# A change to a kernel

A Trainium2 kernel in raw Bass. Each change is traced through the code before it is run; then its result is given, and at the end why.

## The inputs

The reference program's inputs, by name, type and shape:

~~~text
x: float32 [2, 1024, 256]
cond_256: float32 [2, 64]
L0_cond_q_right: float32 [4, 64]
L0_cond_spectral_gate: float32 [1, 1, 1, 64]
L1_cond_Wq: float32 [256, 256]
L1_cond_Wk: float32 [256, 256]
L1_cond_Wv: float32 [256, 256]
L1_cond_Wo: float32 [256, 256]
L1_cond_g1w: float32 [256, 64]
L1_cond_g1b: float32 [256]
L1_cond_b1w: float32 [256, 64]
L1_cond_b1b: float32 [256]
L1_cond_g2w: float32 [256, 64]
L1_cond_g2b: float32 [256]
L1_cond_b2w: float32 [256, 64]
L1_cond_b2b: float32 [256]
L1_cond_gate_w: float32 [1024, 256]
L1_cond_hid_w: float32 [1024, 256]
L1_cond_out_w: float32 [256, 1024]
~~~

## The kernel

This version passes the check below. Parts that the changes do not touch are left out, as marked.

~~~python
import concourse.bass as bass
from concourse import mybir
from contextlib import ExitStack
P = 128
BATCH, SEQ, D = 2, 1024, 256
HEADS, DH = 16, 16
HIDDEN = 1024
QUAT = D // 4
DT = 64
TOK = BATCH * SEQ
NT = TOK // P
CT = 4
CW = CT * P
NCH = NT // CT
BCH = NCH // BATCH
KT = D // P
GH = 4
NG = BATCH * HEADS // GH
LT = SEQ // P
HALF = 512
NHALF = SEQ // HALF
QT = HALF // P
VW = DH + 1
Q_PARTS = (0, 0, 1)
K_PARTS = (0, 1, 0)
PROD_ROWS = DH * len(K_PARTS)
ALL_ROWS = PROD_ROWS + 2
ROWS = 64
PAIRS = GH // 2
SLOTS = 3
EB = 3
PR = 8
LEAD = 10
HT = HIDDEN // P
DVE_CHUNKS = 3
DVE_NORMS = 2
DIRECT = 2
COEFS = 39
QEPS, NEPS = 1e-8, 1e-6
def build(nc, xt, cond, coef, wt, gwt, ft, out):
    f32, f32r, bf16 = mybir.dt.float32, mybir.dt.float32r, mybir.dt.bfloat16
    ALU, ACT, AX = mybir.AluOpType, mybir.ActivationFunctionType, mybir.AxisListType
    ctx = ExitStack()
    with ctx:
        def sb(name, shape, dt, scope=None):
            return (scope or ctx).enter_context(nc.sbuf_tensor(name, shape, dt))
        def sem(name):
            return ctx.enter_context(nc.semaphore(name))
# ... lines 49 to 62 left out
        v_sb = sb("v_sb", [P, NT, HEADS, VW], f32, scope_b)
        q_st = [sb(f"q_st{i}", [P, PAIRS, SEQ], f32r, scope_b) for i in range(SLOTS)]
        k_st = [sb(f"k_st{i}", [P, PAIRS, SEQ], f32r, scope_b) for i in range(SLOTS)]
        scope_p = ExitStack()
        cond_bc = sb("cond_bc", [P, BATCH, DT], f32, scope_p)
# ... lines 68 to 107 left out
        h_hi = [sb(f"h_hi{i}", [P, CW], f32r) for i in range(3)]
        h_lo = [sb(f"h_lo{i}", [P, CW], f32r) for i in range(3)]
        psum = ctx.enter_context(nc.psum_tensor("psum", [P, 8, 512], f32))
        scr_qk = nc.dram_tensor("scr_qk", (2, 2, D, TOK), f32, kind="Internal").ap()
        scr_o = nc.dram_tensor("scr_o", (NG * NHALF, P, HALF), f32, kind="Internal").ap()
        scr_sum = nc.dram_tensor("scr_sum", (NG * NHALF, 2, GH, HALF), f32, kind="Internal").ap()
        scr_max = nc.dram_tensor("scr_max", (NG * NHALF, 2, GH * QT, P), f32, kind="Internal").ap()
        plan, bank_total = {}, [0] * 8
        before = {}
        def plan_tile(key, bank):
            before[key] = bank_total[bank]
            bank_total[bank] += 1
            plan[key] = (len(plan), bank, bank_total[bank])
        def qkv(c):
            return [("QK", c, j) for j in range(4)] + [("V", c, pair) for pair in range(2)]
        NSTEP = NG * NHALF * LT
        UNITS = NG * GH * LT
        GU = GH * LT
        HU = GH * QT
        T_AT = 2
        DIV_AT = 6
        def unit(u):
            half, pair, t, e = u % GU // HU, u % HU // (2 * QT), u % (2 * QT) // 2, u % 2
            return u // GU, e, pair, half * QT + t
        def head_rows(e, n):
            return slice(ROWS * e, ROWS * e + n)
        HEAD_ORDER = ((0, 0), (0, 1), (1, 0), (1, 1))
        WIDE = (UNITS - HU - LEAD) // 2 + 2
        EW = EB + 4
        placed = {WIDE: [("WO", 0, 0)], WIDE + 1: [("WO", 0, 1)], WIDE + 3: [("y_T", 0, 0), ("y_T", 0, 1)],
                  WIDE + 4: [("WO", 1, 0)], WIDE + 5: [("WO", 1, 1)], WIDE + 8: [("y_T", 1, 0)], WIDE + 9: [("y_T", 1, 1)]}
        early_cut = NSTEP - 2 * LT
        fw_loads = {8 * r + 4: r for r in range(6)}
        fw_steps = {8 * r + 7 + i: 2 * r + i for r in range(6) for i in range(2)}
        def max_items(step):
            first = HU + LEAD + 2 * step
            return [("max", first), ("max", first + 1)] if first < UNITS else []
        def side_items(step):
            items = []
            items += placed.get(step, [])
            first = HU + LEAD + 2 * step
            if first % HU == T_AT and first // HU - 1 < NG * NHALF:
                items.append(("T", first // HU - 1))
            return items
        def output_of(n):
            g, half = n // NHALF, n % NHALF
            b, hg = g // (NG // BATCH), g % (NG // BATCH)
            return b * BCH + half, hg // 2, ROWS * (hg % 2)
        def raw_outputs(c, kt):
            return attn[:, c * CT:(c + 1) * CT, :].rearrange("p t d -> p (t d)")[:, kt * HALF:(kt + 1) * HALF]
        normed_no = {}
        complete = [n for n in range(NG * NHALF) if output_of(n)[2]]
        for i, n in enumerate(complete):
            normed_no[output_of(n)[:2]] = i
        max_no = {}
        for item in [("max", u) for u in range(HU + LEAD)] + [i for step in range(NSTEP) for i in max_items(step)]:
            max_no[item] = len(max_no)
        e_no = {("S", 0, 0): 0, ("S", 0, 1): 1}
        for step in range(NSTEP):
            for item in ([("S", step, i) for i in (2, 3) if step <= WIDE] + side_items(step)
                         + [("S", step + 1, i) for i in range(2 if step < WIDE else GH) if step + 1 < NSTEP]):
                e_no[item] = len(e_no)
        wide_no = e_no["S", WIDE, 2]
        by_vector = [n for item, n in e_no.items() if n >= wide_no and item[0] != "S"]
        side_no = {}
        for item in [i for step in range(NSTEP) for i in side_items(step)]:
# ... lines 174 to 192 left out
        def direct(c, j):
            return c < BCH and j < DIRECT
        qk_tiles = [step[1:] for step in prep if step[0] == "QK"]
        qk_no = {tile: i for i, tile in enumerate(qk_tiles)}
        rest_no = {tile: i for i, tile in enumerate(tile for tile in qk_tiles if not direct(*tile))}
        def part_buffer(c, j):
            return 4 + j if j < DIRECT and c % 2 else j
        ring, width = [0], [8]
        def plan_ring(key):
            plan_tile(key, 8 - width[0] + ring[0] % width[0])
            ring[0] += 1
        before_items = [0] * 8
        for step in prep:
            if step[0] == "switch":
                before_items = list(bank_total)
                width[0], ring[0] = 4, 0
            elif step[0] in ("L0", "xs_T"):
                for i in range(2):
                    plan_ring((*step, i))
            elif step[0] in ("QK", "V", "SEL"):
                plan_ring(step)
            elif step == ("item", ("T", 0)):
                plan_ring(("T", 0))
        prep_total = list(bank_total)
        last_use = {}
        for key, (n, _, _) in plan.items():
            if key[0] in ("QK", "V"):
                last_use[key[1]] = max(last_use.get(key[1], (0, ())), (n, key))
        OUT_LAG = 2
        ffn_units = [(c, ht) for c in range(NCH) for ht in range(HT)]
        fin = ([("DIV", NG * NHALF - 2), ("CUT", 2), ("INV", NG * NHALF - 1), ("F", 0), ("F", 1), ("WO", 2, 0), ("WO", 2, 1),
                ("DIV", NG * NHALF - 1), ("F", 2), ("SC", 2), ("CUT", 3), ("F", 3), ("F", 4), ("y_T", 2, 0), ("y_T", 2, 1), ("F", 5), ("WO", 3, 0), ("WO", 3, 1), ("F", 6),
                ("SC", 3), ("F", 7), ("F", 8), ("y_T", 3, 0), ("y_T", 3, 1)]
               + [("F", n) for n in range(9, len(ffn_units) + OUT_LAG)])
        ring[0] = 0
        for step in fin:
            if step[0] == "F":
                n = step[1]
                if n < len(ffn_units):
                    plan_ring(("gate", n))
                    plan_ring(("hid", n))
                if n >= OUT_LAG and ffn_units[n - OUT_LAG][1] == HT - 1:
                    for tt in range(CT):
                        plan_tile(("out", ffn_units[n - OUT_LAG][0], tt), tt)
            elif step[0] in ("WO", "y_T"):
                plan_ring(step)
        coef_loaded = sem("coef_loaded")
        cond_loaded = sem("cond_loaded")
        w_loaded = [sem(f"w_loaded{i}") for i in range(2)]
        x_loaded = [sem(f"x_loaded{c}") for c in range(NCH)]
        f_loaded = sem("f_loaded")
        consts_ready = sem("consts_ready")
        tile_filled = sem("tile_filled")
        evacuated = [sem(f"evacuated{i}") for i in range(8)]
        vector_step = sem("vector_step")
        pool_step = sem("pool_step")
        norms_summed = sem("norms_summed")
        norms_rooted = sem("norms_rooted")
        rot_ready = sem("rot_ready")
        gb_ready = sem("gb_ready")
# ... lines 253 to 264 left out
        parts_saved = [sem(f"parts_saved{i}") for i in range(4 + DIRECT)]
        stack_loaded = [sem(f"stack_loaded{i}") for i in range(SLOTS)]
        max_loaded = [sem(f"max_loaded{i}") for i in range(NHALF * SLOTS)]
        nmax_saved = sem("nmax_saved")
        max_filled = [sem(f"max_filled{e}") for e in range(2)]
# ... lines 270 to 276 left out
        pv_done = sem("pv_done")
        o_copied = sem("o_copied")
        o_half_done = sem("o_half_done")
        nmax_hi_ready = sem("nmax_hi_ready")
# ... lines 281 to 301 left out
        def wait_filled(eng, *key):
            eng.wait_ge(tile_filled, plan[key][0] + 1)
        def wait_evacuated(eng, *key):
            eng.wait_ge(evacuated[plan[key][1]], plan[key][2])
        def wait_bank(eng, *key):
            if before[key]:
                eng.wait_ge(evacuated[plan[key][1]], before[key])
        def bank_of(*key):
            return psum[:, plan[key][1], :]
        def free_sem(*key):
            return evacuated[plan[key][1]]
        def max_slot(item):
            s = 2 * (max_no[item] % 2)
            return psum[:, s:s + 2, :]
        def e_bank(*item):
            n = e_no[item]
            if n < wide_no:
                return psum[:, 4 + n % EB, :]
            k = (n - wide_no) % EW
            return psum[:, k if k < 4 else 4 + (wide_no + k - 4) % EB, :]
        O_BANK = psum[:, 7, :]
        def gb_col(b, norm, off, kt):
            i = 4 * norm + 2 * off + kt
            return gb[:, b, i:i + 1]
        def wait_h_used(eng, n):
            c, ht = ffn_units[n]
            if ht == HT - 1:
                wait_filled(eng, "out", c, CT - 1)
            else:
                eng.wait_ge(h_used, c * (HT - 1) + ht + 1)
        def wait_item(eng, *item):
            eng.wait_ge(max_used, max_no[item] + 1)
        def wait_e_used(eng, *item):
            if item == ("T", 0):
                wait_evacuated(eng, *item)
            elif e_no[item] in by_vector:
                eng.wait_ge(v_used, by_vector.index(e_no[item]) + 1)
            else:
                eng.wait_ge(e_used, scalar_tiles(e_no[item] + 1))
        def scalar_tiles(n):
            return n - sum(v < n for v in by_vector)
        def fw_dst(n, part):
            r, i = n // 2, n % 2
            if r < 4:
                return (fw_hi, fw_lo)[part][:, r // 2, r % 2, i * 512:i * 512 + 512]
            ht = 4 * (r - 4) + 2 * i
            return (fo_hi, fo_lo)[part][:, ht:ht + 2, :].rearrange("p a d -> p (a d)")
        def wait_filled_side(eng, *item):
            eng.wait_ge(side_filled, side_no[item] + 1)
        def wait_saved(eng, j, c):
            count = c // 2 + 1 if j < DIRECT else c + 1
            eng.wait_ge(parts_saved[part_buffer(c, j)], 16 * count)
        def wait_preparation(eng):
            wait_filled(eng, *last_use[NCH - 1][1])
            eng.wait_ge(parts_ready, len(rest_no))
            for j in range(4):
                wait_saved(eng, j, NCH - 1)
                wait_saved(eng, j, NCH - 2)
        block = ctx.enter_context(nc.Block())
        @block.sync
        def _(sp):
            sp.dma_start(qc[:, :], coef).then_inc(coef_loaded, 16)
            def load_x(c):
                sp.dma_start(x_t[c % 2][:, :, :], xt[c].rearrange("p (k t) -> p k t", k=KT)).then_inc(x_loaded[c], 16)
            load_x(1)
            sp.dma_start(gw[:, :, :], gwt).then_inc(cond_loaded, 16)
            sp.dma_start(cond_bc[:, :, :], cond.partition_broadcast(P)).then_inc(cond_loaded, 16)
            def copy_ones():
                for pair in range(PAIRS):
                    for c in range(BCH):
                        wait_evacuated(sp, "SEL", 1, pair, c)
                for i in range(1, SLOTS):
                    for e in range(2):
                        rows = slice(ROWS * e + PROD_ROWS, ROWS * e + ALL_ROWS)
                        sp.dma_start(k_st[i][rows, :, :].bitcast(f32), k_st[0][rows, :, :].bitcast(f32)
                                     ).then_inc(ones_loaded, 16)
            def save_parts(c, j):
                if direct(c, j):
                    wait_evacuated(sp, "QK", c, j)
                else:
                    sp.wait_ge(parts_ready, rest_no[c, j] + 1)
                ch = (j // 2) * P
                sp.dma_start(scr_qk[j % 2, :, ch:ch + P, c * CW:(c + 1) * CW].rearrange("a p t -> p a t"),
                             qk_parts[part_buffer(c, j)][:, :, :].bitcast(f32)
                             ).then_inc(parts_saved[part_buffer(c, j)], 16)
            def load_stack(g):
                b, hg = g // (NG // BATCH), g % (NG // BATCH)
                if g >= SLOTS:
                    sp.wait_ge(pv_done, (g - SLOTS + 1) * NHALF * LT)
                for j in (hg // 2 * 2, hg // 2 * 2 + 1):
                    for c in range(BCH):
                        wait_saved(sp, j, b * BCH + c)
                ch, tok = slice(hg * GH * DH, (hg + 1) * GH * DH), slice(b * SEQ, (b + 1) * SEQ)
                for w, (stack, parts) in enumerate(((q_st, Q_PARTS), (k_st, K_PARTS))):
                    for i, part in enumerate(parts):
                        src = scr_qk[w, part, ch, tok].rearrange("(p e d) t -> e d p t", e=2, d=DH)
                        for e in range(2):
                            row = ROWS * e + DH * i
                            sp.dma_start(stack[g % SLOTS][row:row + DH, :, :].bitcast(f32), src[e]
                                         ).then_inc(stack_loaded[g % SLOTS], 16)
            def load_max(n):
                slot, half = n // NHALF % SLOTS, n % NHALF
                sp.wait_ge(nmax_split, n + 1)
                sp.dma_start(scr_max[n].rearrange("a r l -> r a l"), nmax_t[:, :, :].bitcast(f32)).then_inc(nmax_saved, 16)
                sp.wait_ge(nmax_saved, 16 * (n + 1))
                src = scr_max[n].rearrange("a (e p t) l -> e a p (t l)", e=2, p=PAIRS)
                for e in range(2):
                    sp.dma_start(q_st[slot][ROWS * e + PROD_ROWS:ROWS * e + ALL_ROWS, :, half * HALF:(half + 1) * HALF
                                            ].bitcast(f32), src[e]
                                 ).then_inc(max_loaded[NHALF * slot + half], 16)
            def turn_outputs(n):
                c, kt, row = output_of(n)
                sp.wait_ge(o_copied, 2 * (n + 1))
                sp.dma_start(scr_sum[n, 0], ot[DH:P:32, :]).then_inc(o_saved, 16)
                sp.dma_start(scr_o[n], ot[:, :]).then_inc(o_saved, 16)
                sp.wait_ge(o_saved, 16 * 2 * (n + 1))
                if n == 0:
                    wait_preparation(sp)
                sp.dma_start(row_sums[n % NHALF][:, :], scr_sum[n, 0].rearrange("h (a b) -> (h a) b", b=GH * HALF // P)
                             ).then_inc(sums_loaded[n % NHALF], 16)
                for h in range(GH):
                    rows = slice(row + DH * h, row + DH * (h + 1))
                    sp.dma_start(raw_outputs(c, kt)[rows, :], scr_o[n, 32 * h:32 * h + DH, :]
                                 ).then_inc(o_loaded[n % NHALF], 16)
            def spread_inverses(n):
                c, kt, row = output_of(n)
                sp.wait_ge(o_inverted, n + 1)
                sp.dma_start(scr_sum[n, 1].rearrange("h (a b) -> (h a) b", b=GH * HALF // P), inverses[n % NHALF][:, :]
                             ).then_inc(inverses_saved, 16)
                sp.wait_ge(inverses_saved, 16 * (n + 1))
                used = [i for i, m in enumerate(complete) if m < n and m % NHALF == n % NHALF]
                if used:
                    sp.wait_ge(o_normed, used[-1] + 1)
                for h in range(GH):
                    sp.dma_start(sums[n % NHALF][row + DH * h:row + DH * (h + 1), :], scr_sum[n, 1, h, :].partition_broadcast(DH)
                                 ).then_inc(inverses_spread[n % NHALF], 16)
            for step in prep:
                what, rest = step[0], step[1:]
                if what == "L0" and rest[0] + 2 < NCH:
                    wait_filled(sp, "L0", rest[0], 1)
                    load_x(rest[0] + 2)
                elif what == "QK":
                    save_parts(*rest)
                    if rest == (1, 1):
                        load_stack(1)
                elif step == ("item", ("pair", 0, 1)):
                    copy_ones()
                elif step == ("item", ("T", 0)):
                    load_max(0)
            load_stack(2)
            for n in range(1, NG * NHALF):
                load_max(n)
                if n % NHALF and SLOTS <= n // NHALF + 2 < NG:
                    load_stack(n // NHALF + 2)
                if n >= 2:
                    spread_inverses(n - 2)
                turn_outputs(n - 1)
            spread_inverses(NG * NHALF - 2)
            turn_outputs(NG * NHALF - 1)
            spread_inverses(NG * NHALF - 1)
            def store(c, first, last):
                for tt in range(first, last):
                    wait_evacuated(sp, "out", c, tt)
                rows = slice((c % BCH) * CW + first * P, (c % BCH) * CW + last * P)
                sp.dma_start(out[c // BCH, rows, :].rearrange("(t p) d -> p t d", p=P),
                             attn[:, c * CT + first:c * CT + last, :]).then_inc(stored, 16)
            for c in range(NCH - 1):
                store(c, 0, CT)
            for tt in range(CT):
                store(NCH - 1, tt, tt + 1)
            sp.wait_ge(stored, 16 * (NCH - 1 + CT))
        @block.gpsimd
        def _(pool):
            nc.gpsimd.memset(neg_half[:, :], -0.5).then_inc(pool_step, 1)
            nc.gpsimd.memset(ident[:, :], 0.0).then_inc(pool_step, 1)
            pool.wait_ge(pool_step, 2)
            nc.gpsimd.affine_select(out=ident[:, :], in_=ident[:, :], compare_op=ALU.not_equal, fill=1.0, base=0,
                                    pattern=[[-1, P]], channel_multiplier=1).then_inc(consts_ready, 1)
            pool.wait_ge(consts_ready, 1)
            nc.gpsimd.tensor_tensor(diag64[:, :], ident[:, 0:QUAT], ident[:, QUAT:P], ALU.add).then_inc(consts_ready, 1)
            nc.gpsimd.memset(sel[:, :, :, :, :].bitcast(f32), 0.0).then_inc(sel_cleared, 1)
            pool.wait_ge(norms_summed, 1)
            nc.gpsimd.tensor_tensor(small[:, 10:12], small[:, 6:8], neg_half[:, 0:2], ALU.pow).then_inc(norms_rooted, 1)
            nc.gpsimd.memset(v_sb[:, :, :, DH:VW], 1.0).then_inc(consts_ready, 1)
            def low_weights(i):
                pool.wait_ge(w_hi_ready, i + 1)
                hi, lo = (w_hi[:, i, :, :], w_lo[:, i, :, :]) if i < 3 else (wo_hi[:, :, :], wo_lo[:, :, :])
                nc.gpsimd.tensor_tensor(lo, w_raw[:, i, :, :], hi.bitcast(f32), ALU.subtract).then_inc(w_lo_ready, 1)
            def low_part(c):
                for kt in range(KT):
                    pool.wait_ge(xn_hi_ready, KT * c + kt + 1)
                    nc.gpsimd.tensor_tensor(xn_lo[c % 2][:, kt, :], xf[:, kt, :],
                                            xn_hi[c % 2][:, kt, :].bitcast(f32), ALU.subtract
                                            ).then_inc(xn_lo_ready, 1)
            def inverse_root(norm, c):
                pool.wait_ge(ms_ready, NCH * norm + c + 1)
                t = slice(c * CT, (c + 1) * CT)
                nc.gpsimd.tensor_tensor(inv_rms[:, norm, t], ms[:, norm, t], neg_half[:, :], ALU.pow
                                        ).then_inc(inv_ready, 1)
            def add_residuals(c):
                t = slice(c * CT, (c + 1) * CT)
                nc.gpsimd.tensor_tensor(x1[:, t, :], x1[:, t, :], attn[:, t, :], ALU.add).then_inc(x12_ready, 1)
            def low_part2(c, kt):
                pool.wait_ge(yn_hi_ready, KT * c + kt + 1)
                nc.gpsimd.tensor_tensor(yn_lo[c][:, kt, :], yn_f[:, kt, :], yn_hi[c][:, kt, :].bitcast(f32),
                                        ALU.subtract).then_inc(yn_lo_ready, 1)
            def split_maxima(n):
                wait_e_used(pool, "T", n)
                if n:
                    pool.wait_ge(nmax_saved, 16 * n)
                nc.gpsimd.tensor_copy(nmax_t[:, 0, :], nmax_raw[:, :]).then_inc(nmax_hi_ready, 1)
                pool.wait_ge(nmax_hi_ready, n + 1)
                nc.gpsimd.tensor_tensor(nmax_t[:, 1, :], nmax_raw[:, :], nmax_t[:, 0, :].bitcast(f32),
                                        ALU.subtract).then_inc(nmax_split, 1)
            for step in prep:
# ... lines 517 to 525 left out
                elif step[0] == "QK" and not direct(*step[1:]):
                    c, j = step[1:]
                    n = rest_no[c, j]
                    wait_evacuated(pool, "QK", c, j)
                    parts = qk_parts[part_buffer(c, j)]
                    nc.gpsimd.tensor_tensor(parts[:, 1, :], qk_rest[n % 3][:, :], parts[:, 0, :].bitcast(f32),
                                            ALU.subtract).then_inc(parts_ready, 1)
            def split_outputs(c):
                for kt in range(KT):
                    pool.wait_ge(o_normed, normed_no[c, kt] + 1)
                    if 0 < c <= BCH:
                        wait_filled_side(pool, "WO", c - 1, 1)
                    elif c > BCH:
                        wait_filled(pool, "WO", c - 1, 1)
                    nc.gpsimd.tensor_copy(at_hi[:, kt, :], raw_outputs(c, kt)).then_inc(at_hi_ready, 1)
                    pool.wait_ge(at_hi_ready, KT * c + kt + 1)
                    nc.gpsimd.tensor_tensor(at_lo[:, kt, :], raw_outputs(c, kt), at_hi[:, kt, :].bitcast(f32),
                                            ALU.subtract).then_inc(at_lo_ready, 1)
            def normalise(n):
                c, kt, _ = output_of(n)
                pool.wait_ge(o_loaded[n % NHALF], 16 * GH * (n // NHALF + 1))
                pool.wait_ge(inverses_spread[n % NHALF], 16 * GH * (n // NHALF + 1))
                nc.gpsimd.tensor_tensor(raw_outputs(c, kt), raw_outputs(c, kt), sums[n % NHALF][:, :], ALU.mult
                                        ).then_inc(o_normed, 1)
            wait_preparation(pool)
            for step in range(NSTEP):
                if step in fw_steps:
                    n = fw_steps[step]
                    pool.wait_ge(f_loaded, 16 * (n // 2 + 1))
                    nc.gpsimd.tensor_copy(fw_dst(n, 0), f_raw[:, n % 2, :]).then_inc(fw_hi_ready, 1)
                    pool.wait_ge(fw_hi_ready, n + 1)
                    nc.gpsimd.tensor_tensor(fw_dst(n, 1), f_raw[:, n % 2, :], fw_dst(n, 0).bitcast(f32), ALU.subtract
                                            ).then_inc(fw_ready, 1)
                for item in side_items(step):
                    if item[0] == "T":
                        split_maxima(item[1])
                    elif item[0] == "WO" and item[2] == 1:
                        wait_e_used(pool, *item)
                        inverse_root(1, item[1])
                        add_residuals(item[1])
                        if item[1] == 0:
                            split_outputs(1)
                    elif item[0] == "y_T":
                        low_part2(item[1], item[2])
                if step % LT == 0 and step // LT - 2 in complete:
                    normalise(step // LT - 2)
                if step == early_cut:
                    split_outputs(0)
            for step in fin:
                if step[0] == "CUT":
                    split_outputs(step[1])
                elif step[0] == "DIV":
                    normalise(step[1])
                elif step[0] == "SC":
                    inverse_root(1, step[1])
                elif step[0] == "WO" and step[2] == 1:
                    c = step[1]
                    for pair in range(2):
                        wait_evacuated(pool, "WO", c, pair)
                    add_residuals(c)
                elif step[0] == "y_T":
                    low_part2(step[1], step[2])
                elif step[0] == "F" and 1 <= step[1] <= len(ffn_units):
                    n = step[1] - 1
                    pool.wait_ge(h_hi_ready, n + 1)
                    nc.gpsimd.tensor_tensor(h_lo[n % 3][:, :], h_f[n % 2][:, :], h_hi[n % 3][:, :].bitcast(f32),
                                            ALU.subtract).then_inc(h_lo_ready, 1)
        @block.scalar
        def _(act):
            act.dma_start(x_t[0][:, :, :], xt[0].rearrange("p (k t) -> p k t", k=KT)).then_inc(x_loaded[0], 16)
            for i in range(2):
                act.dma_start(w_raw[:, 2 * i:2 * i + 2, :, :], wt[:, 2 * i:2 * i + 2, :, :]).then_inc(w_loaded[i], 16)
            def sum_squares(norm, t, src):
                n = norm * NT + t
                if n >= 2:
                    act.wait_ge(squares_done, n - 1)
                nc.scalar.activation(squares[:, n % 2, :], src, ACT.Square, accum_out=sumsq[:, norm, t:t + 1]
                                     ).then_inc(squares_done, 1)
            def square_tokens(c):
                for pair in range(2):
                    wait_filled(act, "L0", c, pair)
                    for i in range(2):
                        sum_squares(0, c * CT + 2 * pair + i, bank_of("L0", c, pair)[:, i * D:(i + 1) * D])
            def norm_affine(norm, c, kt):
                b = c // BCH
                key = ("y_T" if norm else "xs_T", c, kt)
                act.wait_ge(gb_ready, 1)
                if norm:
                    act.wait_ge(yn_lo_ready, KT * (c - 1) + kt + 1)
                elif c:
                    act.wait_ge(xn_lo_ready, KT * (c - 1) + kt + 1)
                wait_filled(act, *key)
                nc.scalar.activation((yn_f if norm else xf)[:, kt, :], bank_of(*key), ACT.Identity,
                                     scale=gb_col(b, norm, 0, kt), bias=gb_col(b, norm, 1, kt)
                                     ).then_inc(free_sem(*key), 1)
# ... lines 621 to 633 left out
            def copy_maxima(n, src):
                if n:
                    act.wait_ge(nmax_split, n)
                return nc.scalar.activation(nmax_raw[:, :], src[0:HU, 0:P], ACT.Copy)
            for step in prep:
# ... lines 639 to 646 left out
                elif what == "SEL" and rest[0] == 0:
                    _, pair, c = rest
                    wait_filled(act, *step)
                    nc.scalar.activation(q_st[0][:, pair, c * CW:(c + 1) * CW], bank_of(*step), ACT.Copy
                                         ).then_inc(free_sem(*step), 1)
                elif what == "SC" and rest[0] >= DVE_CHUNKS:
# ... lines 653 to 686 left out
            def copy_o_bank(o, part):
                cols = slice(part * (HALF // 2), (part + 1) * (HALF // 2))
                if part:
                    act.wait_ge(pv_done, LT * (o + 1))
                else:
                    act.wait_ge(o_half_done, o + 1)
                    if o:
                        act.wait_ge(o_saved, 16 * 2 * o)
                nc.scalar.activation(ot[:, cols], O_BANK[:, cols], ACT.Copy).then_inc(o_copied, 1)
            def side_item(item):
                act.wait_ge(side_filled, side_no[item] + 1)
                src = e_bank(*item)
                copy_maxima(item[1], src).then_inc(e_used, 1)
            wait_filled(act, *last_use[NCH - 1][1])
            act.wait_ge(w_lo_ready, 4)
            for s in range(NSTEP + 1):
                for h in range(GH if s < NSTEP else 0):
                    if s and s % LT == 0 and h == PAIRS and s < WIDE:
                        copy_o_bank(s // LT - 1, 0)
                    e, pair = HEAD_ORDER[h]
# ... lines 707 to 709 left out
                    nc.scalar.activation(prob[(GH * s + h) % PR][:, :], e_bank("S", s, h), ACT.Exp
                                         ).then_inc(e_used, 1)
                if s and s % LT == 0 and s < WIDE:
                    copy_o_bank(s // LT - 1, 1)
                for item in side_items(s) if s < WIDE else []:
                    side_item(item)
                if s in fw_loads:
# ... lines 717 to 720 left out
            def high_hidden(n):
                wait_evacuated(act, "hid", n)
                if n >= 3:
                    wait_h_used(act, n - 3)
                nc.scalar.activation(h_hi[n % 3][:, :], h_f[n % 2][:, :], ACT.Copy).then_inc(h_hi_ready, 1)
            for step in fin:
                what, rest = step[0], step[1:]
                if what == "WO":
                    c, pair = rest
                    wait_evacuated(act, "WO", c, pair)
                    for i in range(2):
                        sum_squares(1, c * CT + 2 * pair + i, attn[:, c * CT + 2 * pair + i, :])
                elif what == "y_T":
                    norm_affine(1, *rest)
                elif what == "F":
# ... lines 736 to 745 left out
        def _(dve):
            steps = [0]
            def link(ins):
                steps[0] += 1
                ins.then_inc(vector_step, 1)
                dve.wait_ge(vector_step, steps[0])
# ... lines 752 to 756 left out
            for pair in range(PAIRS):
                heads = ident[:, 2 * DH * pair:2 * DH * (pair + 1)].rearrange("p (e d) -> p e d", e=2).unsqueeze(2)
                for w, parts in enumerate((Q_PARTS, K_PARTS)):
                    for part in range(2):
                        at = [i for i, x in enumerate(parts) if x == part]
                        dst = sel[:, pair, w, part, :].rearrange("p (e i d) -> p e i d", e=2, d=DH)
                        step = at[-1] - at[0] if len(at) > 1 else 1
# ... lines 764 to 775 left out
            def r(k):
                return right[:, :, k:k + 1]
            for k, (a, b, op) in enumerate(((1, 2, ALU.add), (3, 2, ALU.subtract), (1, 3, ALU.subtract),
                                            (2, 1, ALU.subtract))):
                last = nc.vector.tensor_tensor(tmp[:, :, k:k + 1], r(a), r(b), op)
# ... lines 781 to 802 left out
            def mean_squares(norm, c):
                t = slice(c * CT, (c + 1) * CT)
                nc.vector.tensor_scalar(ms[:, norm, t], sumsq[:, norm, t], 1.0 / D, NEPS, ALU.mult, ALU.add
                                        ).then_inc(ms_ready, 1)
            def scale_tokens(norm, c, src, dst, ready):
                dve.wait_ge(inv_ready, NCH * norm + c + 1)
                for i in range(CT):
                    n = c * CT + i
                    last = nc.vector.tensor_scalar(dst[:, i, :], src[:, n, :], inv_rms[:, norm, n:n + 1], None,
                                                   ALU.mult)
                last.then_inc(ready, 1)
            def copy_tokens(c):
                for pair in range(2):
                    t = c * CT + 2 * pair
                    dve.wait_ge(squares_done, t + 2)
                    nc.vector.tensor_copy(x1[:, t:t + 2, :], bank_of("L0", c, pair).rearrange("p (t d) -> p t d", t=2)
                                          ).then_inc(free_sem("L0", c, pair), 1)
            def item_of_max_slot(item):
                what, n = item[0], item[1]
                slot = max_slot(item)
                dve.wait_ge(max_filled[unit(item[1])[1]], item[1] // 2 + 1)
                if what == "max":
                    b, (_, e, pair, t) = n // HU % 2, unit(n)
                    t %= QT
                    nc.vector.tensor_reduce(out=nmax[:, b, e, pair, t:t + 1], in_=slot, axis=AX.XY, op=ALU.max,
                                            negate=True).then_inc(max_used, 1)
            def late_item(item):
                what, c = item[0], item[1]
                dve.wait_ge(side_filled, side_no[item] + 1)
                src = e_bank(*item)
                if what == "WO":
                    t = c * CT + 2 * item[2]
                    nc.vector.tensor_tensor(attn[:, t:t + 2, :], src.rearrange("p (t d) -> p t d", t=2),
# ... lines 836 to 855 left out
            def copy_o_bank_late(o):
                dve.wait_ge(pv_done, LT * (o + 1))
                dve.wait_ge(o_saved, 16 * 2 * o)
                nc.vector.tensor_copy(ot[:, :], O_BANK).then_inc(o_copied, 2)
            def invert_sums(n):
                dve.wait_ge(sums_loaded[n % NHALF], 16 * (n // NHALF + 1))
                if n >= NHALF:
                    dve.wait_ge(inverses_saved, 16 * (n - NHALF + 1))
                nc.vector.reciprocal(inverses[n % NHALF][:, :], row_sums[n % NHALF][:, :]).then_inc(o_inverted, 1)
            for step in prep:
# ... lines 866 to 889 left out
                elif what == "QK" and direct(*rest):
                    c, j = rest
                    parts = qk_parts[part_buffer(c, j)]
                    dve.wait_ge(part1_ready, qk_no[c, j] + 1)
                    nc.vector.scalar_tensor_tensor(out=parts[:, 1, :], in0=bank_of("QK", c, j),
                                                   scalar=1.0 if j % 2 else DH ** -0.5,
                                                   in1=parts[:, 0, :].bitcast(f32), op0=ALU.mult, op1=ALU.subtract
                                                   ).then_inc(free_sem("QK", c, j), 1)
                elif what == "SEL" and rest[0] == 1:
                    _, pair, c = rest
                    wait_filled(dve, *step)
                    nc.vector.tensor_scalar(k_st[0][:, pair, c * CW:(c + 1) * CW], bank_of(*step), ones_col[:, 0:1], None,
                                            ALU.add).then_inc(free_sem(*step), 1)
                elif what == "item" and rest[0][0] == "pair":
# ... lines 904 to 908 left out
            for s in range(NSTEP):
                for i, item in enumerate(max_items(s)):
                    if i == 1 and s % LT == DIV_AT and s >= LT:
                        invert_sums(s // LT - 1)
                    item_of_max_slot(item)
                if s >= LT and s % LT == DIV_AT and len(max_items(s)) < 2:
                    invert_sums(s // LT - 1)
                if s == WIDE:
                    wait_preparation(dve)
                if s >= WIDE:
                    if s % LT == 0:
                        copy_o_bank_late(s // LT - 1)
                    for item in side_items(s):
                        late_item(item)
            copy_o_bank_late(NSTEP // LT - 1)
            for step in fin:
                what, rest = step[0], step[1:]
                if what == "INV":
                    invert_sums(rest[0])
                    continue
                if what in ("CUT", "DIV"):
                    continue
                if what == "WO":
                    c, pair = rest
                    t = c * CT + 2 * pair
                    wait_filled(dve, "WO", c, pair)
                    nc.vector.tensor_tensor(attn[:, t:t + 2, :], bank_of("WO", c, pair).rearrange("p (t d) -> p t d", t=2),
                                            x1[:, t:t + 2, :], ALU.add).then_inc(free_sem("WO", c, pair), 1)
                    continue
                if what == "SC":
# ... lines 939 to 942 left out
                    continue
                if what == "y_T":
                    c, kt = rest
                    wait_evacuated(dve, "y_T", c, kt)
                    nc.vector.tensor_copy(yn_hi[c][:, kt, :], yn_f[:, kt, :]).then_inc(yn_hi_ready, 1)
                    continue
# ... lines 949 to 964 left out
        def _(pe):
            def blocks(dst, srcs):
                for i, src in enumerate(srcs):
                    last = nc.tensor.transpose(dst[:, i * P:(i + 1) * P], src, ident[:, :])
                return last
            def transposes(key, srcs):
                wait_bank(pe, *key)
                blocks(bank_of(*key), srcs).then_inc(tile_filled, 1)
            def y_blocks(kt):
                return [xs2[:, t, kt * P:(kt + 1) * P] for t in range(CT)]
            def project_out(dst, pair):
                for i in range(2):
                    t = slice((2 * pair + i) * P, (2 * pair + i + 1) * P)
                    last = split_product(dst[:, i * D:(i + 1) * D],
                                         [(at_hi[:, kt, t], at_lo[:, kt, t]) for kt in range(KT)],
                                         [(wo_hi[:, kt, :], wo_lo[:, kt, :]) for kt in range(KT)])
                return last
            def split_product(dst, stationary, moving, first=True, last=True):
                passes = [(s, m) for (sh, sl), (mh, ml) in zip(stationary, moving)
                          for s, m in ((sl, mh), (sh, ml), (sh, mh))]
                for i, (s, m) in enumerate(passes):
                    ins = nc.tensor.matmul(dst, s, m, start=first and i == 0, stop=last and i == len(passes) - 1)
                return ins
            pe.wait_ge(consts_ready, 1)
            def qkv_ready(c):
                for kt in range(KT):
                    wait_evacuated(pe, "xs_T", c, kt)
                pe.wait_ge(xn_lo_ready, KT * (c + 1))
            def operands_loaded(g):
                loads = g // SLOTS + (1 if g % SLOTS else 0)
                if loads:
                    pe.wait_ge(stack_loaded[g % SLOTS], 16 * 4 * len(K_PARTS) * loads)
            def scores_to_max(item, half):
                g, e, pair, lt = unit(item[1])
                rows = head_rows(e, PROD_ROWS)
                return nc.tensor.matmul(max_slot(item)[:, half, :], q_st[g % SLOTS][rows, pair, lt * P:(lt + 1) * P],
                                        k_st[g % SLOTS][rows, pair, half * 512:(half + 1) * 512],
                                        start=True, stop=True)
            def max_around(item, step, heads):
                pe.wait_ge(max_used, max_no[item] - 1)
                if item[1] % GU == 0:
                    operands_loaded(item[1] // GU)
                scores_to_max(item, 0)
                for i in heads:
                    scores(step, i)
                scores_to_max(item, 1).then_inc(max_filled[unit(item[1])[1]], 1)
# ... lines 1011 to 1032 left out
            def transpose_maxima(n, dst):
                wait_item(pe, "max", HU * n + HU - 1)
                return nc.tensor.transpose(dst[0:HU, 0:P], nmax[:, n % 2, :, :, :].rearrange("p e a t -> p (e a t)"),
                                           ident[:, :])
            def wait_e_bank(n):
                if n < wide_no:
                    if n >= EB:
                        pe.wait_ge(e_used, n - EB + 1)
                    return
                if n < wide_no + 4:
                    pe.wait_ge(max_used, len(max_no))
                pe.wait_ge(e_used, scalar_tiles(n - EW + 1))
                behind = sum(v <= n - EW for v in by_vector)
                if behind:
                    pe.wait_ge(v_used, behind)
            def do_side(item):
# ... lines 1049 to 1051 left out
                if what == "T":
                    last = transpose_maxima(n, dst)
                elif what == "WO":
                    pe.wait_ge(at_lo_ready, KT * (n + 1))
                    last = project_out(dst, item[2])
# ... lines 1057 to 1060 left out
            def scores(s, i):
                g, half, kt = s // (NHALF * LT), s // LT % NHALF, s % LT
                n = e_no["S", s, i]
                e, pair = HEAD_ORDER[i]
                rows = head_rows(e, ALL_ROWS)
                wait_e_bank(n)
                if s % LT == 0 and i == 0:
                    pe.wait_ge(max_loaded[NHALF * (g % SLOTS) + half], 16 * 2 * (g // SLOTS + 1))
                nc.tensor.matmul(e_bank("S", s, i), k_st[g % SLOTS][rows, pair, kt * P:(kt + 1) * P],
                                 q_st[g % SLOTS][rows, pair, half * HALF:(half + 1) * HALF],
                                 start=True, stop=True).then_inc(scores_filled[e], 1)
            def values(s, part=None):
                g, kt = s // (NHALF * LT), s % LT
                b, hg = g // (NG // BATCH), g % (NG // BATCH)
                cols = slice(0, HALF) if part is None else slice(part * (HALF // 2), (part + 1) * (HALF // 2))
                wait_e_used(pe, "S", s, 3)
                if kt == 0 and part != 1:
                    if s:
                        pe.wait_ge(o_copied, 2 * (s // LT))
                    else:
                        pe.wait_ge(o_cleared, 1)
                if kt == LT - 1 and part == 1:
                    pe.wait_ge(o_copied, 2 * (s // LT) + 1)
                for i, (e, pair) in enumerate(HEAD_ORDER):
                    h = 2 * pair + e
                    last = nc.tensor.matmul(O_BANK[32 * h:32 * h + VW, cols], v_sb[:, b * LT + kt, hg * GH + h, :],
                                            prob[(GH * s + i) % PR][:, cols], start=kt == 0 and part != 1,
                                            stop=kt == LT - 1, skip_group_check=True)
# ... lines 1089 to 1092 left out
            for step in prep:
# ... lines 1094 to 1135 left out
                elif what == "SEL":
# ... lines 1137 to 1139 left out
                    wait_bank(pe, *step)
                    parts = qk_parts[part_buffer(c, w)]
                    nc.tensor.matmul(bank_of(*step), sel[:, pair, w, 0, :], parts[:, 0, :], start=True, stop=False)
                    nc.tensor.matmul(bank_of(*step), sel[:, pair, w, 1, :], parts[:, 1, :], start=False, stop=True
                                     ).then_inc(tile_filled, 1)
                elif step == ("item", ("T", 0)):
# ... lines 1146 to 1149 left out
            for i in range(4, 8):
                pe.wait_ge(evacuated[i], prep_total[i])
            pe.wait_ge(ones_loaded, 16 * 2 * (SLOTS - 1))
            pe.wait_ge(w_lo_ready, 4)
            for s in range(NSTEP + 1):
                items = max_items(s) if s < NSTEP else []
                pair = len(items) >= 2 and items[0][0] == items[-1][0] == "max"
                if s == 0:
                    for i in range(2):
                        scores(s, i)
                if s >= WIDE:
                    if s == WIDE:
                        for i in (2, 3):
                            scores(s, i)
# ... lines 1164 to 1172 left out
                    values(s - 1, 0)
                if s < NSTEP:
                    if pair:
                        max_around(items[0], s, (2, 3))
                    else:
                        for i in (2, 3):
                            scores(s, i)
                for item in side_items(s) if s < NSTEP else []:
                    do_side(item)
                if s >= 1:
                    values(s - 1, 1)
                if s + 1 < NSTEP:
                    if pair:
                        max_around(items[-1], s + 1, (0, 1))
                    else:
                        for i in (0, 1):
                            scores(s + 1, i)
            pe.wait_ge(e_used, scalar_tiles(len(e_no)))
            pe.wait_ge(v_used, len(by_vector))
            for step in fin:
                what, rest = step[0], step[1:]
                if what == "WO":
                    c, pair = rest
                    pe.wait_ge(at_lo_ready, KT * (c + 1))
                    wait_bank(pe, "WO", c, pair)
                    project_out(bank_of("WO", c, pair), pair).then_inc(tile_filled, 1)
                    continue
                if what == "y_T":
                    c, kt = rest
                    pe.wait_ge(ys_ready, c + 1)
                    transposes(("y_T", c, kt), y_blocks(kt))
                    continue
                if what != "F":
                    continue
                n = rest[0]
                if n == OUT_LAG:
                    pe.wait_ge(max_used, len(max_no))
                if n < len(ffn_units):
                    c, ht = ffn_units[n]
                    if n == 0:
                        pe.wait_ge(fw_ready, len(fw_steps))
                    if n == 1:
                        pe.wait_ge(o_copied, 2 * NG * NHALF)
                    if ht == 0:
                        pe.wait_ge(yn_lo_ready, KT * (c + 1))
                    cols = slice(ht * P, (ht + 1) * P)
                    for w, name in enumerate(("gate", "hid")):
                        wait_bank(pe, name, n)
                        split_product(bank_of(name, n),
                                      [(fw_hi[:, w, kt, cols], fw_lo[:, w, kt, cols]) for kt in range(KT)],
                                      [(yn_hi[c][:, kt, :], yn_lo[c][:, kt, :]) for kt in range(KT)]
                                      ).then_inc(tile_filled, 1)
                if n >= OUT_LAG:
                    m = n - OUT_LAG
                    c, ht = ffn_units[m]
                    pe.wait_ge(h_lo_ready, m + 1)
                    for tt in range(CT):
                        if ht == 0:
                            wait_bank(pe, "out", c, tt)
                        t = slice(tt * P, (tt + 1) * P)
                        ins = split_product(bank_of("out", c, tt)[:, 0:D], [(h_hi[m % 3][:, t], h_lo[m % 3][:, t])],
                                            [(fo_hi[:, ht, :], fo_lo[:, ht, :])], ht == 0, ht == HT - 1)
                        if ht == HT - 1:
                            ins.then_inc(tile_filled, 1)
                    if ht < HT - 1:
                        ins.then_inc(h_used, 1)
def layouts(x, q_right, gate, wq, wk, wv, wo, norm_w, norm_b, cond, gate_w, hid_w, out_w):
    import numpy as _np
    def turned(w):
        rows, cols = w.shape
        return w.T.reshape(cols // P, P, rows).transpose(1, 0, 2)
    xt = x.reshape(NCH, CW, KT, P).transpose(0, 3, 2, 1).reshape(NCH, P, KT * CW)
    wt = _np.stack([turned(w) for w in (wq, wk, wv, wo)], axis=1)
    gwt = _np.concatenate([w.reshape(KT, P, DT).transpose(1, 0, 2) for w in norm_w], axis=1)
    biases = _np.concatenate([b.reshape(KT, P).T for b in norm_b], axis=1)
# ... lines 1248 to 1260 left out
def kernel(**inputs):
# ... lines 1262 to 1273 left out
    for name, value in laid.items():
        arrays[f"in_{name}"] = _np.ascontiguousarray(value)
        args.append(nc.dram_tensor(f"in_{name}", value.shape, _mybir.dt.from_np(value.dtype), kind="ExternalInput").ap())
    args.append(nc.dram_tensor("out_x", (BATCH, SEQ, D), _mybir.dt.float32, kind="ExternalOutput").ap())
# ... lines 1278 to 1281 left out
~~~

## The check

Each version is built for the chip and then run in the instruction-level simulator with its race detector on. The run must end, and the outputs must be finite and agree with the reference within bounds. A version can fail by a data race, a semaphore race, a deadlock, NaN or inf, wrong values, a read of memory that it has not written, or a refusal by the build. The simulator fills memory that was never written with NaN and refuses most reads of bytes that still belong to an earlier tile. The race detector takes semaphore waits and drains, with what follows from them, as order. Queue order serves between TensorE's matmuls and transposes, except in the row-tile case below; on another engine it does not order a compute instruction's write after an earlier compute instruction's read, whatever the distance. It also counts as data races, when nothing orders them, two engines on one PSUM bank and 32-partition quadrant, reads included; two matmuls from different row tiles of one tiling mode into one bank and quadrant; and two Pool instructions in which different Q7 cores both read or both write the same 16 partitions, the cores being counted from each operand's start partition. A wait on an engine's compute instruction covers its earlier compute instructions. Most reads of SBUF or PSUM bytes last written under another tensor's name are refused, padding included.

## Change 1, to the kernel above

~~~diff
--- before.py
+++ after.py
@@ -134,8 +134,8 @@
         HEAD_ORDER = ((0, 0), (0, 1), (1, 0), (1, 1))
         WIDE = (UNITS - HU - LEAD) // 2 + 2
         EW = EB + 4
-        placed = {WIDE: [("WO", 0, 0)], WIDE + 1: [("WO", 0, 1)], WIDE + 3: [("y_T", 0, 0), ("y_T", 0, 1)],
-                  WIDE + 4: [("WO", 1, 0)], WIDE + 5: [("WO", 1, 1)], WIDE + 8: [("y_T", 1, 0)], WIDE + 9: [("y_T", 1, 1)]}
+        placed = {WIDE: [("WO", 0, 0)], WIDE + 1: [("WO", 0, 1)], WIDE + 5: [("y_T", 0, 0)], WIDE + 6: [("y_T", 0, 1)],
+                  WIDE + 7: [("WO", 1, 0)], WIDE + 8: [("WO", 1, 1)]}
         early_cut = NSTEP - 2 * LT
         fw_loads = {8 * r + 4: r for r in range(6)}
         fw_steps = {8 * r + 7 + i: 2 * r + i for r in range(6) for i in range(2)}
@@ -220,7 +220,7 @@
                 last_use[key[1]] = max(last_use.get(key[1], (0, ())), (n, key))
         OUT_LAG = 2
         ffn_units = [(c, ht) for c in range(NCH) for ht in range(HT)]
-        fin = ([("DIV", NG * NHALF - 2), ("CUT", 2), ("INV", NG * NHALF - 1), ("F", 0), ("F", 1), ("WO", 2, 0), ("WO", 2, 1),
+        fin = ([("DIV", NG * NHALF - 2), ("CUT", 2), ("INV", NG * NHALF - 1), ("F", 0), ("y_T", 1, 0), ("y_T", 1, 1), ("F", 1), ("WO", 2, 0), ("WO", 2, 1),
                 ("DIV", NG * NHALF - 1), ("F", 2), ("SC", 2), ("CUT", 3), ("F", 3), ("F", 4), ("y_T", 2, 0), ("y_T", 2, 1), ("F", 5), ("WO", 3, 0), ("WO", 3, 1), ("F", 6),
                 ("SC", 3), ("F", 7), ("F", 8), ("y_T", 3, 0), ("y_T", 3, 1)]
                + [("F", n) for n in range(9, len(ffn_units) + OUT_LAG)])
@@ -384,15 +384,16 @@
                 sp.dma_start(scr_qk[j % 2, :, ch:ch + P, c * CW:(c + 1) * CW].rearrange("a p t -> p a t"),
                              qk_parts[part_buffer(c, j)][:, :, :].bitcast(f32)
                              ).then_inc(parts_saved[part_buffer(c, j)], 16)
-            def load_stack(g):
+            def load_stack(g, which=(0, 1)):
                 b, hg = g // (NG // BATCH), g % (NG // BATCH)
                 if g >= SLOTS:
                     sp.wait_ge(pv_done, (g - SLOTS + 1) * NHALF * LT)
-                for j in (hg // 2 * 2, hg // 2 * 2 + 1):
+                for j in (hg // 2 * 2 + w for w in which):
                     for c in range(BCH):
                         wait_saved(sp, j, b * BCH + c)
                 ch, tok = slice(hg * GH * DH, (hg + 1) * GH * DH), slice(b * SEQ, (b + 1) * SEQ)
-                for w, (stack, parts) in enumerate(((q_st, Q_PARTS), (k_st, K_PARTS))):
+                for w in which:
+                    stack, parts = ((q_st, Q_PARTS), (k_st, K_PARTS))[w]
                     for i, part in enumerate(parts):
                         src = scr_qk[w, part, ch, tok].rearrange("(p e d) t -> e d p t", e=2, d=DH)
                         for e in range(2):
@@ -451,11 +452,11 @@
             load_stack(2)
             for n in range(1, NG * NHALF):
                 load_max(n)
-                if n % NHALF and SLOTS <= n // NHALF + 2 < NG:
-                    load_stack(n // NHALF + 2)
                 if n >= 2:
                     spread_inverses(n - 2)
                 turn_outputs(n - 1)
+                if SLOTS <= n // NHALF + 2 < NG:
+                    load_stack(n // NHALF + 2, (n % NHALF,))
             spread_inverses(NG * NHALF - 2)
             turn_outputs(NG * NHALF - 1)
             spread_inverses(NG * NHALF - 1)
@@ -562,9 +563,9 @@
                     elif item[0] == "WO" and item[2] == 1:
                         wait_e_used(pool, *item)
                         inverse_root(1, item[1])
-                        add_residuals(item[1])
                         if item[1] == 0:
                             split_outputs(1)
+                        add_residuals(item[1])
                     elif item[0] == "y_T":
                         low_part2(item[1], item[2])
                 if step % LT == 0 and step // LT - 2 in complete:
@@ -1199,6 +1200,8 @@
                     continue
                 if what == "y_T":
                     c, kt = rest
+                    if (c, kt) == (1, 0):
+                        pe.wait_ge(o_copied, 2 * NG * NHALF)
                     pe.wait_ge(ys_ready, c + 1)
                     transposes(("y_T", c, kt), y_blocks(kt))
                     continue
@@ -1211,8 +1214,6 @@
                     c, ht = ffn_units[n]
                     if n == 0:
                         pe.wait_ge(fw_ready, len(fw_steps))
-                    if n == 1:
-                        pe.wait_ge(o_copied, 2 * NG * NHALF)
                     if ht == 0:
                         pe.wait_ge(yn_lo_ready, KT * (c + 1))
                     cols = slice(ht * P, (ht + 1) * P)
~~~

### Trace

1. The diff, in order.
 - `placed`: y_T(0,·) moves to WIDE+5 and +6, WO(1,·) to WIDE+7 and +8, and y_T(1,·) leaves. This touches `e_no`, `side_no`, `by_vector` and the E banks.
 - `fin`: y_T(1,0) and y_T(1,1) go between F 0 and F 1. This touches the ring banks 4..7 and the `tile_filled` and `evacuated` numbers.
 - `load_stack(g, which)`: loads the q half or the k half of a stack.
 - SP loop: half stacks load after `turn_outputs(n - 1)`, q at even n and k at odd n.
 - Pool: `add_residuals` runs after `split_outputs(1)`.
 - PE: the `o_copied` 32 wait moves from F 1 to y_T(1,0).

2. Constants. NSTEP = 128, UNITS = 256, HU = 16, WIDE = (256-16-10)//2+2 = 117. The side items become 116: T 15; 117: WO(0,0); 118: WO(0,1); 122: y_T(0,0); 123: y_T(0,1); 124: WO(1,0); 125: WO(1,1). T steps satisfy 26+2s ≡ 2 mod 16 with `first // HU - 1 < NG * NHALF` = 16, so s = 116 is the last. Every item lies below 128, so each is issued.

3. E banks. `e_no`, `side_no` and `by_vector` are all rebuilt from `side_items`. Is a bank reused too early? For n past `wide_no` PE waits for `scalar_tiles(n - EW + 1)` and for `behind` items of DVE, which is every tile up to n-7, and the seven banks repeat with period 7. Bank 7 is not among them. The rotation follows the new numbers with no fixed constant.

4. `xs2` for chunks 0 and 1. `late_item` and `do_side` are partly left out. The printed `late_item` start waits `side_filled` for its own item, so DVE reaches WO(1,1) at 125 only after y_T(0,1) at 123 has been transposed. Scaling chunk 1 in or after WO(1,1) therefore follows the reads of chunk 0. Where exactly `ys_ready` is raised is not printed. It cannot sit in the late y_T item of the same chunk, since that item waits for the transposes that need it.

5. Fin banks. The ring restarts at 0 with width 4: gate0 4, hid0 5, y_T(1,0) 6, y_T(1,1) 7, gate1 4, hid1 5, WO(2,0) 6, WO(2,1) 7. Could bank 7 still hold O? The first user is now y_T(1,1). PE waits `o_copied` 2*8*2 = 32 before y_T(1,0), which includes `copy_o_bank_late(15)`. gate1 now uses bank 4, guarded by `wait_bank` on gate0, so the wait removed from F 1 is not missed. Bank 6 was an E bank; PE passes `e_used` and `v_used` totals before fin. Plan numbers run gate0, hid0, y_T, y_T, gate1, the same as PE issue order, so `tile_filled` values match.

6. Does the earlier `o_copied` wait close a cycle? DVE's last copy waits `pv_done` 128, from PE's s = 128 pass before fin, and `o_saved` 16*2*15, from SP's `turn_outputs(14)`. That SP step needs `load_max(15)` (T 15 at 116) and `spread_inverses(13)` (`invert_sums(13)` at s = 118). None of these need PE's fin, so there is no cycle.

7. ACT `norm_affine(1, 1, kt)`. It waits `yn_lo_ready` KT*0+kt+1 = 1, then 2. Those come from Pool's `low_part2(0, kt)`, which itself waited for DVE's `yn_hi_ready`, so both readers of `yn_f[:, kt]` are finished. It also waits `gb_ready` and `wait_filled`, and increments `free_sem` for bank 6 or 7. `gb_col` uses b = 1//2 = 0, which is correct. Reading PSUM and writing SBUF is legal for ACT.

8. DVE fin y_T(1,kt): `wait_evacuated` follows ACT, the copy writes `yn_hi[1]`, and `yn_hi_ready` becomes 3 and 4. Pool's `low_part2(1, kt)` waits for 3 and 4. Chunk 2 in ACT waits `yn_lo_ready` 3 and 4, so it cannot overwrite `yn_f` early. PE's F 8 (c = 1) waits 4, and fin puts it far later.

9. `xs2` at SC 2. Is it overwritten while PE still transposes chunk 1? The side item that once ordered this is gone. DVE now passes y_T(1,0) and y_T(1,1) in fin, each through `wait_evacuated`, which follows ACT's `wait_filled`, before it meets SC 2. That closes the write after read.

10. Order across engines in fin. Pool: DIV 14, CUT 2, y_T(1,·), F 1. DVE: INV 15, F 0, y_T(1,·). INV 15 needs SP's `turn_outputs(15)`, which needs `o_inverted` 15 from s = 126 and the last O copy; neither needs a later fin step. CUT 2 needs `wait_filled_side` WO(1,1) at 125 and DIV 14. PE's F 0 needs `yn_lo_ready` 2, raised by Pool at steps 122 and 123. PE's F 2 needs `h_lo_ready` 1, raised at Pool's F 1 after its y_T pair, for which PE has already issued the transposes. The order is the same everywhere.

11. Half stacks. n = 2: g = 3, q only; n = 3: g = 3, k; n = 6: g = 5, q; n = 11: g = 7, k; n = 12 gives g = 8 and stops. Each g from 3 to 7 gets both halves, 6+6 DMAs, 16*12 = 192, equal to `16 * 4 * len(K_PARTS)`. The wait j = hg//2*2 + w matches `scr_qk[j % 2]`, so q needs even j and k odd j: the right save is awaited for the right half.

12. Does a half overwrite slot g%3 while in use? `pv_done` (g-2)*16 remains in each call. At n = 2 that is 16: group 0 is finished, its score matmuls being earlier on PE. Group g+3 increments follow `pv_done`, hence follow PE's wait for g, so the count is unambiguous. `load_max(2g)` comes after n = 2g-4 and 2g-3, so its slot is already released.

13. Is the later k load a deadlock? PE needs it at unit 32g, step 16g-13; for g = 3, step 35. SP at n = 3 needs T 3 (step 20), `invert_sums(1)` (s = 22) and `o_copied` 6 (ACT, s = 24). In general 16g-28, 16g-26 and 16g-24, all before 16g-13. For g = 7 that is 84, 86, 88 against 99. Pool's `normalise(m)` at step 8(m+2) needs SP's iteration m+2 spread; the stack half now ahead of it waits `pv_done` at most 8(m+1), already passed by `turn_outputs(m)`.

14. Pool swap. `split_outputs(1)` reads attn chunk 1 and writes `at_hi` and `at_lo`, guarded by WO(0,1) filled. `add_residuals(0)` writes x1 chunk 0, after `wait_e_used` WO(0,1). The regions are disjoint, and `x12_ready` still counts chunks 0, 1, 2, 3. `inverse_root` stays ahead of both, so DVE's scaling is not held.

15. Weighing. No fault was found. The riskiest new access is y_T(1,1) writing bank 7, closed by `pe.wait_ge(o_copied, 2 * NG * NHALF)`. Next is SC 2 over `xs2`, closed by DVE's `wait_evacuated(dve, "y_T", c, kt)`. The residual doubt lies in left-out lines of `late_item` and the fin F steps. The forecast is a pass.

Verdict before the run: it passes the check (chance of passing: 88 in 100).

### Result

The version passed the check. It also gave the right result on a Trainium2 chip.

## Why change 1 passed

A near version failed with a data race:

~~~text
PsumBankConflict: PSUM bank conflict (core 0): DVE READ(psum) and the earlier PE WRITE(psum) both use PSUM bank 7, partitions 0-31, and nothing orders them: the earlier instruction is PE instruction #2363 and engine DVE is only synchronized with PE instructions through #2344.
Prior Instruction I-7244 :  PE Matmult out=[dt.float32@psum_set+3840:[[4096, 128], [1, 128]]] in=[dt.float32@ident_set:[[128, 128], [1, 128]], dt.float32@f_raw_set+640:[[1024, 128], [1, 128]]] start_tensor_calc=True stop_tensor_calc=True is_transpose=True tile_size=(128, 128) tile_position=(0, 0) 
[cut]
~~~

From that version to this one:

~~~diff
--- before.py
+++ after.py
@@ -1201,4 +1201,6 @@
                 if what == "y_T":
                     c, kt = rest
+                    if (c, kt) == (1, 0):
+                        pe.wait_ge(o_copied, 2 * NG * NHALF)
                     pe.wait_ge(ys_ready, c + 1)
                     transposes(("y_T", c, kt), y_blocks(kt))
@@ -1213,6 +1215,4 @@
                     if n == 0:
                         pe.wait_ge(fw_ready, len(fw_steps))
-                    if n == 1:
-                        pe.wait_ge(o_copied, 2 * NG * NHALF)
                     if ht == 0:
                         pe.wait_ge(yn_lo_ready, KT * (c + 1))
~~~

The change moves `("y_T", 1, 0), ("y_T", 1, 1)` into `fin` ahead of `("F", 1)`. The ring of four starts at bank 4, so F 0 takes banks 4 and 5, and the transposes take 6 and 7. y_T(1,1) becomes the first new user of bank 7, which is `O_BANK`. DVE still has to read it in `copy_o_bank_late(NSTEP // LT - 1)`. `wait_bank` gives no protection, because it counts only planned tiles and O is not one.

The line that holds is `pe.wait_ge(o_copied, 2 * NG * NHALF)`, a wait for 32, now taken at `(c, kt) == (1, 0)`. In the kernel before the change it stood at `n == 1`, and there hid1 was the first tile on bank 7.

The near version kept it at `n == 1`, after both transposes. Its message names a transpose into psum+3840 = 7·512 + 256, block 2 of bank 7, reading offset 640 = 2·256 + 128. That is `y_blocks` with t = 2, kt = 1. y_T(2,1) and y_T(3,1) also get bank 7, but they come after F 1's wait, so the writer is y_T(1,1). The DVE read is likely the last O copy, as the message does not print it.

The rule, that two engines on one bank and quadrant need an order, is in the message and in the Trainium skill's PSUM page.

The trace in hindsight. Step 5 decided it: it places y_T(1,1) on bank 7, names the remaining O copy, and closes with the wait for 32. It also shows why F 1 no longer needs that wait: gate1 is on bank 4 and hid1 on bank 5. Step 6 rightly checks that the earlier wait closes no cycle. Recounted, the half-stack numbers in steps 11 to 13 hold (192 per group; 84, 86, 88 against 99).

Step 4 rested on left-out lines for where `ys_ready` is raised, step 9 on the left-out SC body, and step 6 on the partly printed s = 128 pass. The pass settles these doubts for the checker, and the chip run gave the right result.

To carry over. When PSUM tiles are inserted into a rotating bank plan, recompute which tile first lands on a bank held by data outside the plan, and check that the wait for that data's last reader stands before that tile.
